# A change to a kernel

A Trainium2 kernel in Tile. Each change is traced through the code before it is run; then its result is given, and at the end why.

## The inputs

From the reference program:

~~~python
kernel_name = 'mk_decoder_preln_d1_seqx_r4_18aae9'
~~~

The reference program's inputs, by name, type and shape:

~~~text
x: float32 [4, 1024, 256]
ctx_1024: float32 [4, 77, 256]
mask_SxS2_ik0: int32 [1024, 77]
L0_attn_w_qkv: float32 [256, 768]
L0_attn_w_out: float32 [256, 256]
L0_xattn_Wq: float32 [256, 256]
L0_xattn_bq: float32 [256]
L0_xattn_Wk: float32 [256, 256]
L0_xattn_bk: float32 [256]
L0_xattn_Wv: float32 [256, 256]
L0_xattn_bv: float32 [256]
L0_xattn_Wo: float32 [256, 256]
L0_xattn_bo: float32 [256]
L0_ffn_clip_x: float32 [1]
L0_ffn_clip_down: float32 [1]
L0_ffn_w_gate: float32 [704, 256]
L0_ffn_w_up: float32 [704, 256]
L0_ffn_w_down: float32 [256, 704]
~~~

## The kernel

This version passes the check below. Parts that the changes do not touch are left out, as marked.

~~~python
from contextlib import ExitStack
import concourse.bass as bass
import concourse.tile as tile
from concourse import mybir
from concourse._compat import with_exitstack
from concourse.masks import make_identity
F32 = mybir.dt.float32
BF16 = mybir.dt.bfloat16
I32 = mybir.dt.int32
I8 = mybir.dt.int8
AF = mybir.ActivationFunctionType
ALU = mybir.AluOpType
AX = mybir.AxisListType
PSUM = bass.MemoryType.PSUM
P = 128
NEG = -1.0e30
QMAX = 127.0
EPS = 1e-5
@with_exitstack
def decoder_layer(
    ctx: ExitStack,
    tc: tile.TileContext,
# ... lines 23 to 41 left out
):
    nc = tc.nc
    B, S, D = x.shape
    SK = ctx_in.shape[1]
    FF = w_gate.shape[0]
    NT = S // P
    NC = D // P
    H, HD, SL = 16, 16, 32
    NP = 2
    NS = 2
    NJ = 4
    NH = 2
    HT = NT // NH
    HS = S // NH
    NF = (FF + P - 1) // P
    FR = [min(P, FF - i * P) for i in range(NF)]
    QSCALE = 1.0 / HD**0.5
    const = ctx.enter_context(tc.tile_pool(name="const", bufs=1))
    xpool = ctx.enter_context(tc.tile_pool(name="xpool", bufs=1))
    fw = ctx.enter_context(tc.tile_pool(name="fw", bufs=1))
    small = ctx.enter_context(tc.tile_pool(name="small", bufs=3))
    xb = [xpool.tile([P, NT, D], F32, name=f"x{b}", tag=f"x{b}") for b in range(B)]
    def load_x(b, hf):
        nc.sync.dma_start(
            out=xb[b][:, hf * HT : (hf + 1) * HT, :],
            in_=x[b, hf * HS : (hf + 1) * HS, :].rearrange("(t p) d -> p t d", p=P),
        )
    w_pool = ctx.enter_context(tc.tile_pool(name="w_pool", bufs=1))
    w_s = w_pool.tile([P, NC, 3 * D], F32, name="w_s")
    wo_s = w_pool.tile([P, NC, D], F32, name="wo_s")
# ... lines 72 to 77 left out
        for hf in range(NH):
            load_x(b, hf)
    ident = const.tile([P, P], F32, name="ident")
    make_identity(nc, ident)
    ident_bf = const.tile([P, P], BF16, name="ident_bf")
    nc.vector.tensor_copy(ident_bf, ident)
    nokey = const.tile([P, 1], F32, name="nokey")
    neghalf = const.tile([P, NT], F32, name="neghalf")
    nc.gpsimd.memset(neghalf, -0.5)
    sig = []
    for i, clip in enumerate((clip_x, clip_down)):
        sg = const.tile([P, 1], F32, name=f"sig{i}")
        nc.scalar.dma_start(out=sg, in_=clip.partition_broadcast(P))
        nc.scalar.activation(sg, sg, AF.Exp, scale=-1.0)
        sig.append(sg)
    def sigmoids():
        for sg in sig:
            nc.vector.tensor_scalar(sg, sg, 1.0, None, ALU.add)
            nc.vector.reciprocal(sg, sg)
    mv3 = const.tile([P, B, NT, 2], F32, name="mv3")
    rs3 = const.tile([P, B, NT], F32, name="rs3")
    xmax = const.tile([P, B * NT], F32, name="xmax")
    wgT = fw.tile([P, NC, FF], BF16, name="wgT")
    wuT = fw.tile([P, NC, FF], BF16, name="wuT")
    wdT = fw.tile([P, NF, D], BF16, name="wdT")
    gsc = fw.tile([P, NF], F32, name="gsc")
    usc = fw.tile([P, NF], F32, name="usc")
    dsc = fw.tile([P, NC], F32, name="dsc")
    dsc_row = fw.tile([P, D], F32, name="dsc_row")
    nc.gpsimd.memset(gsc, 0.0)
    nc.gpsimd.memset(usc, 0.0)
    def begin_rstd(mv):
        n = mv.shape[1]
        ve = small.tile([P, NT], F32, name="ve")[:, :n]
        nc.vector.tensor_scalar(ve, mv[:, :, 1], EPS, None, ALU.add)
        r0 = small.tile([P, NT], F32, name="r0")[:, :n]
        nc.gpsimd.tensor_tensor(r0, ve, neghalf[:, :n], ALU.pow)
        return ve, r0
    def end_rstd(begun, r):
        ve, r0 = begun
        n = ve.shape[1]
        a = small.tile([P, NT], F32, name="nra")[:, :n]
        nc.vector.tensor_tensor(a, r0, r0, ALU.mult)
        c = small.tile([P, NT], F32, name="nrc")[:, :n]
        nc.vector.scalar_tensor_tensor(c, a, -0.5, ve, ALU.mult, ALU.mult)
        nc.vector.scalar_tensor_tensor(r, c, 1.5, r0, ALU.add, ALU.mult)
    class Stats:
        def __init__(self, b, hf, mv, rs):
            self.b, self.t0 = b, hf * HT
            self.mv, self.rs = mv, rs
        def tiles(self, i0, i1, then=False):
            st = small.tile([P, HT, 6], F32, name="bnst")
            for i in range(i0, i1):
                nc.vector.bn_stats(st[:, i, :], xb[self.b][:, self.t0 + i, :])
            for i in range(i0, i1):
                nc.vector.bn_aggr(self.mv[:, i, :], st[:, i, :])
            if then:
                self.begun = begin_rstd(self.mv)
        def end(self):
            end_rstd(self.begun, self.rs)
    with ExitStack() as att:
        att.enter_context(tc.manual_schedule(engines=None))
        wp = att.enter_context(tc.tile_pool(name="wp", bufs=1))
        stage = att.enter_context(tc.tile_pool(name="stage", bufs=2))
        work = att.enter_context(tc.tile_pool(name="work", bufs=2))
        ps_b = att.enter_context(tc.tile_pool(name="ps_b", bufs=8, space=PSUM))
        def bank(name):
            return ps_b.tile([P, 512], F32, name=name, tag="b")
        rows, qrows, onerow = [], [], []
        for o in range(NS):
            m = wp.tile([P, 1], F32, name=f"rows{o}")
            w = wp.tile([P, 1], F32, name=f"onerow{o}")
            for dst, first, n in ((m, o * HD, HD), (w, (1 - o) * HD, 1)):
                at = stage.tile([P, NJ, HD], F32, name="at", tag="at", bufs=4)
# ... lines 152 to 162 left out
            q = wp.tile([P, 1], F32, name=f"qrows{o}")
# ... lines 164 to 167 left out
        ones = wp.tile([1, P], F32, name="ones")
        nc.gpsimd.memset(ones, 1.0)
        f = stage.tile([P, 2, P], F32, name="cb_f", tag="stage")
# ... lines 171 to 180 left out
        cown = wp.tile([P, 2, P], BF16, name="cown")
        nc.vector.tensor_copy(cown, f)
        cboth = wp.tile([P, 2 * P], BF16, name="cboth")
        nc.vector.memset(cboth, 0.0)
        nc.vector.tensor_copy(cboth[:, P:], f[:, 0, :])
        def slot_of(v, h):
            return v.rearrange("p h e -> p (h e)")[:, h * (HD + 1) : h * (HD + 1) + SL]
        vtiles = []
        for i in range(5):
            t = wp.tile([P, 2, H + 1, HD + 1], F32, name=f"vt{i}")
            nc.gpsimd.memset(t, 1.0)
            vtiles.append(t)
        turn = {"v": 0}
        def next_of(key, tiles):
            turn[key] += 1
            return tiles[(turn[key] - 1) % len(tiles)]
        wq_s, wk_s, wv_s = (w_s[:, :, i * D : (i + 1) * D] for i in range(3))
        wq_x = wp.tile([P, NC, D], F32, name="wq_x")
        wo_x = wp.tile([P, NC, D], F32, name="wo_x")
        kx = wp.tile([P, NP, NS, B * SK], F32, name="kx")
        vx = wp.tile([SK, B, H + 1, HD + 1], F32, name="vx")
        mb_n = wp.tile([P, NT, SK], BF16, name="mb_n")
        mb_t = wp.tile([SK, S], BF16, name="mb_t")
        bq_p = wp.tile([P, NP, NS], F32, name="bq_p")
        bk_p = wp.tile([P, NP, NS], F32, name="bk_p")
        bv_r = wp.tile([1, D], F32, name="bv_r")
        bo_b = wp.tile([P, D], F32, name="bo_b")
        def prep_cross():
            wx, cT, raws = {}, [], {}
            def load_biases():
                with nc.allow_non_contiguous_dma(reason="256-element biases"):
                    for name, src in (("q", bq), ("k", bk)):
                        raws[name] = small.tile([P, NP], F32, name="raw_b")
                        nc.sync.dma_start(out=raws[name], in_=src.rearrange("(g p) -> p g", p=P))
                nc.sync.dma_start(out=bv_r, in_=bv.rearrange("(o d) -> o d", o=1))
                nc.sync.dma_start(out=bo_b, in_=bo.partition_broadcast(P))
            def biases():
                for name, dst, by, plus in (("q", bq_p, qrows, None), ("k", bk_p, rows, onerow)):
                    for o in range(NS):
                        nc.vector.tensor_scalar(dst[:, :, o], raws[name], by[o], None, ALU.mult)
                        if plus is not None:
                            nc.vector.tensor_scalar(
                                dst[:, :, o], dst[:, :, o], plus[o], None, ALU.add
                            )
            def transposed(w, name, dst=None):
                def load():
                    raws[name] = stage.tile([P, NC, D], F32, name="raw_w", tag="stage")
                    nc.sync.dma_start(out=raws[name], in_=w.rearrange("(c p) i -> p c i", p=P))
                def turn():
                    wx[name] = dst
                    if dst is None:
                        wx[name] = work.tile([P, NC, D], F32, name=name, tag="wkv", bufs=1)
                    for ic in range(NC):
# ... lines 234 to 240 left out
                        nc.vector.tensor_copy(wx[name][:, ic, :], ps[:, 0:D])
                return [load, turn]
            def load_context():
                raws["c"] = stage.tile([SK, B, D], F32, name="craw", tag="stage")
                nc.sync.dma_start(out=raws["c"], in_=ctx_in.rearrange("b k d -> k b d"))
            def context():
                for c in range(NC):
                    t = work.tile([P, B, SK], F32, name="cT", tag="cT", bufs=2)
                    ps = bank("ps_c")
                    for b in range(B):
                        nc.tensor.transpose(
                            ps[:, b * SK : (b + 1) * SK],
                            raws["c"][:, b, c * P : (c + 1) * P],
                            ident[:SK, :SK],
                        )
                    nc.vector.tensor_copy(t.rearrange("p b k -> p (b k)"), ps[:, : B * SK])
                    cT.append(t)
            def keys():
                for g in range(NP):
                    ps = bank("ps_kx")
                    for c in range(NC):
                        nc.tensor.matmul(
                            ps[:, : B * SK],
                            wx["wk_x"][:, c, g * P : (g + 1) * P],
                            cT[c].rearrange("p b k -> p (b k)"),
                            start=(c == 0),
                            stop=(c == NC - 1),
# ... lines 268 to 277 left out
            def vals(b0, clear=False):
                if clear:
                    nc.gpsimd.memset(vx, 1.0)
                for b in range(b0, b0 + 2):
                    ps = bank("ps_vx")
                    for c in range(NC):
                        nc.tensor.matmul(
                            ps[:SK, :D],
                            cT[c][:, b, :],
                            wx["wv_x"][:, c, :],
                            start=(c == 0),
                            stop=False,
                        )
                    nc.tensor.matmul(ps[:SK, :D], ones[:, :SK], bv_r, start=False, stop=True)
                    nc.vector.tensor_copy(
                        vx[:, b, 0:H, 0:HD], ps[:SK, :D].rearrange("p (h d) -> p h d", d=HD)
                    )
            def load_mask():
                raws["m"] = stage.tile([P, NT, SK], I32, name="mraw", tag="stage")
                nc.sync.dma_start(out=raws["m"], in_=mask.rearrange("(t p) k -> p t k", p=P))
            def mask_bias():
                nc.vector.tensor_scalar(mb_n, raws["m"], 0.0, NEG, ALU.is_equal, ALU.mult)
                best = small.tile([P, NT], F32, name="best")
                nc.vector.tensor_reduce(best, mb_n, AX.X, ALU.max)
                least = raws["l"] = small.tile([P, 1], F32, name="least")
                nc.vector.tensor_reduce(least, best, AX.X, ALU.min)
                nc.vector.tensor_scalar(least, least, -NEG, None, ALU.mult)
                nc.vector.tensor_tensor(least, least, least, ALU.subtract)
                raws["w"] = stage.tile([P, P], F32, name="allones", tag="stage")
                nc.gpsimd.memset(raws["w"], 1.0)
            def mask_T():
                ps = ps_b.tile([P, NT, P], BF16, name="ps_m", tag="b")
                for t in range(NT):
                    nc.tensor.transpose(ps[:SK, t, :], mb_n[:, t, :], ident_bf)
                nc.vector.tensor_copy(mb_t, ps[:SK].rearrange("p t q -> p (t q)"))
                ps = bank("ps_nk")
                nc.tensor.matmul(ps[:, 0:1], raws["w"], raws["l"], start=True, stop=True)
                nc.vector.tensor_copy(nokey, ps[:, 0:1])
            return [
                [load_biases, biases],
                transposed(Wk, "wk_x"),
                [load_context, context],
                [keys],
                transposed(Wv, "wv_x"),
                [lambda: vals(0, True), lambda: vals(2)],
                [load_mask, mask_bias, mask_T],
                transposed(Wq, "wq_x", wq_x),
                transposed(Wo, "wo_x", wo_x),
            ]
        def row_scale(raw, rows, scale_out):
            a = small.tile([P, 1], F32, name="wamax")
            nc.vector.tensor_reduce(a[:rows], raw, AX.X, ALU.max, apply_absolute_value=True)
            nc.vector.tensor_scalar(scale_out, a[:rows], 1.0 / QMAX, None, ALU.mult)
            inv = small.tile([P, 1], F32, name="winv")
            nc.vector.reciprocal(inv[:rows], scale_out)
            return inv
        def quantise_rows(raw, rows, inv, q):
            q8 = small.tile([P, FF], I8, name="w8", bufs=1)[:rows, : raw.shape[1]]
            nc.vector.tensor_scalar(q8, raw, inv[:rows], None, ALU.mult)
            nc.vector.tensor_copy(q, q8)
        def prep_ffn():
            def rows_of(w, dst, sc, f):
                n = FR[f]
                kept = {}
                def load():
                    kept["raw"] = stage.tile([P, D], F32, name="raw_f", tag="stage")
                    nc.sync.dma_start(out=kept["raw"][:n], in_=w[f * P : f * P + n, :])
                def scale():
                    kept["i"] = row_scale(kept["raw"][:n], n, sc[:n, f : f + 1])
                def quant():
                    kept["q"] = stage.tile([P, D], BF16, name="q_f", tag="stage_q")
                    quantise_rows(kept["raw"][:n], n, kept["i"], kept["q"][:n])
                def turn():
                    ps = ps_b.tile([P, NC, P], BF16, name="ps_f", tag="b")
                    for c in range(NC):
                        nc.tensor.transpose(
                            ps[:, c, :n], kept["q"][:n, c * P : (c + 1) * P], ident_bf[:n, :n]
                        )
                    nc.vector.tensor_copy(dst[:, :, f * P : f * P + n], ps[:, :, :n])
                return [load, scale, quant, turn]
            def down(c):
                kept = {}
                def load():
                    kept["raw"] = stage.tile([P, FF], F32, name="raw_d", tag="stage")
                    nc.sync.dma_start(out=kept["raw"], in_=w_down[c * P : (c + 1) * P, :])
                def scale():
                    kept["i"] = row_scale(kept["raw"], P, dsc[:, c : c + 1])
                def quant():
                    kept["q"] = stage.tile([P, FF], BF16, name="q_d", tag="stage_q")
                    quantise_rows(kept["raw"], P, kept["i"], kept["q"])
                    kept["w"] = stage.tile([P, P], F32, name="wide", tag="stage")
                    nc.vector.tensor_copy(kept["w"], dsc[:, c : c + 1].to_broadcast([P, P]))
                def turn():
                    ps = ps_b.tile([P, NF, P], BF16, name="ps_d", tag="b")
                    for f in range(NF):
                        n = FR[f]
                        nc.tensor.transpose(ps[:n, f, :], kept["q"][:, f * P : f * P + n], ident_bf)
                    full = FF // P
                    nc.vector.tensor_copy(
                        wdT[:, :full, c * P : (c + 1) * P], ps[:, :full, :]
                    )
                    if full < NF:
                        n = FR[-1]
                        nc.vector.tensor_copy(wdT[:n, full, c * P : (c + 1) * P], ps[:n, full, :])
                    ps = bank("ps_ds")
                    nc.tensor.transpose(ps[:, :P], kept["w"], ident)
                    nc.vector.tensor_copy(dsc_row[:, c * P : (c + 1) * P], ps[:, :P])
                return [load, scale, quant, turn]
            pieces = []
            for w, dst, sc in ((w_gate, wgT, gsc), (w_up, wuT, usc)):
                for f in range(NF):
                    pieces.append(rows_of(w, dst, sc, f))
            return pieces + [down(c) for c in range(NC)]
        class Job:
            def __init__(self, kind, b):
                self.kind, self.b = kind, b
                self.st = {}
                self.xn, self.xnT, self.vs, self.q, self.k = {}, {}, {}, {}, {}
                self.aN, self.aT, self.mx, self.pts, self.av = {}, {}, {}, {}, {}
        def stats_of(job, hf):
            mv = small.tile([P, HT, 2], F32, name="mv", bufs=6)
            rs = small.tile([P, HT], F32, name="rs", bufs=6)
            job.st[hf] = Stats(job.b, hf, mv, rs)
            return job.st[hf]
        def normed(job, hf, tiles):
            eng = nc.vector if job is jobs[0] else nc.gpsimd
            for i in tiles:
                t = hf * HT + i
                xn = work.tile([P, D], F32, name="xn", tag="xn", bufs=4)
                job.xn[hf, i] = xn
                eng.tensor_scalar(
                    xn,
                    xb[job.b][:, t, :],
                    job.st[hf].mv[:, i, 0:1],
                    job.st[hf].rs[:, i : i + 1],
                    ALU.subtract,
                    ALU.mult,
                )
        def normed_T(job, hf):
            xnT = work.tile([P, NC, HS], F32, name="xnT", tag="xnT", bufs=4)
            for c in range(NC):
                ps = bank("ps_t")
                for i in range(HT):
                    nc.tensor.transpose(
                        ps[:, i * P : (i + 1) * P], job.xn[hf, i][:, c * P : (c + 1) * P], ident
                    )
                if c == 0:
# ... lines 425 to 428 left out
        def add_bias(job, hf):
            xs = xb[job.b][:, hf * HT : (hf + 1) * HT, :]
            nc.gpsimd.tensor_tensor(
                xs, xs, bo_b.unsqueeze(1).to_broadcast([P, HT, D]), ALU.add
            )
# ... lines 434 to 448 left out
        def project(job, g, which, hf):
            out = job.q if which == "q" else job.k
            w = wq_x if job.kind == "X" else (wq_s if which == "q" else wk_s)
            if hf == 0:
                for o in range(NS):
                    out[g, o] = work.tile([P, S], F32, name=which, tag="qk", bufs=8)
# ... lines 455 to 463 left out
            for o in range(NS):
                dst = out[g, o][:, hf * HS : (hf + 1) * HS]
                if job.kind == "X":
                    nc.scalar.activation(
                        dst, ps, AF.Identity, bias=bq_p[:, g, o : o + 1], scale=qrows[o]
                    )
                elif which == "q":
                    nc.scalar.activation(dst, ps, AF.Copy, scale=qrows[o])
                else:
                    nc.scalar.activation(dst, ps, AF.Identity, bias=onerow[o], scale=rows[o])
        def max_bias(job, g, o, u):
            if u == 0:
                job.mx[g, o] = work.tile([P, NJ, NT], F32, name="mx", tag="mx", bufs=3)
            job.nb = banks = [bank("sc_n") for _ in range(NJ)]
            for j in range(NJ):
                if job.kind == "S" and j % 2:
                    continue
                if job.kind == "S":
                    nc.tensor.matmul(
                        banks[j].rearrange("p (i a k) -> p i a k", i=2, a=2)[:, :, 1, :],
                        ident_bf,
                        cown,
                        start=True,
                        stop=True,
                        skip_group_check=True,
                    )
                else:
                    nc.tensor.matmul(
                        banks[j][:, : HT * SK],
                        ident_bf,
                        mb_n[:, u * HT : (u + 1) * HT, :].rearrange("p t k -> p (t k)"),
                        start=True,
                        stop=False,
                    )
        def maxima(job, g, o, u):
            q, mx, banks = job.q[g, o], job.mx[g, o], job.nb
            if job.kind == "S":
                k = job.k[g, o]
                for i in range(2):
                    t = 2 * u + i
                    k0 = max(t - 1, 0)
                    n = (t + 1 - k0) * P
                    for j in range(NJ):
                        r = slice(j * SL, (j + 1) * SL)
                        nc.tensor.matmul(
# ... lines 509 to 511 left out
                            start=j % 2 == 1,
                            stop=True,
                            skip_group_check=True,
                        )
                tiles = 2
            else:
                k = kx[:, g, o, job.b * SK : (job.b + 1) * SK]
                banks = [t[:, : HT * SK] for t in banks]
                for i in range(HT):
                    t = u * HT + i
                    for j in range(NJ):
                        r = slice(j * SL, (j + 1) * SL)
                        nc.tensor.matmul(
                            banks[j][:, i * SK : (i + 1) * SK],
                            q[r, t * P : (t + 1) * P],
                            k[r, :],
                            start=False,
                            stop=(i == HT - 1),
                        )
                tiles = HT
            for j in range(NJ):
                if job.kind == "S" and j % 2:
                    for i in range(2):
                        t = 2 * u + i
                        n = 2 * P if t else P
                        junk = work.tile([P, 2 * P], BF16, name="junk", tag="junk", bufs=1)
                        nc.vector.tensor_tensor_reduce(
                            out=junk[:, 2 * P - n :],
                            in0=banks[j][:, (i + 1) * 2 * P - n : (i + 1) * 2 * P],
                            in1=cboth[:, 2 * P - n :],
                            scale=-1.0,
                            scalar=-NEG,
                            op0=ALU.add,
                            op1=ALU.min,
                            accum_out=mx[:, j, t : t + 1],
                        )
                    continue
                if job.kind == "S" and u == 0:
                    parts = ((0, 1, banks[j][:, P : 2 * P]), (1, 2, banks[j][:, 2 * P :]))
                else:
                    parts = ((tiles * u, tiles * (u + 1), banks[j]),)
                for a, b, scores in parts:
                    nc.vector.tensor_reduce(
                        mx[:, j, a:b],
                        scores.rearrange("p (i k) -> p i k", i=b - a),
                        AX.X,
                        ALU.max,
                        negate=True,
                    )
        def put_maxima(job, g, o):
# ... lines 562 to 565 left out
            mxT = work.tile([NJ * NT, P], F32, name="mxT", tag="mxT", bufs=2)
# ... lines 567 to 573 left out
        def weight_bias(job, g, o, u):
            job.tb = banks = [bank("sc_t") for _ in range(NJ)]
            if job.kind == "X":
                s = slice(u * HS, (u + 1) * HS)
                for j in range(NJ):
                    nc.tensor.matmul(
                        banks[j][:SK], ident_bf[:SK, :SK], mb_t[:, s], start=True, stop=False
                    )
        def weights(job, g, o, u):
            q, banks = job.q[g, o], job.tb
            if job.kind == "S":
                k = job.k[g, o]
                w = 0
                for i in range(2):
                    t = 2 * u + i
                    n = min(2 * P, S - t * P)
                    for j in range(NJ):
                        r = slice(j * SL, (j + 1) * SL)
                        nc.tensor.matmul(
                            banks[j][:, w : w + n],
                            k[r, t * P : (t + 1) * P],
                            q[r, t * P : t * P + n],
                            start=True,
                            stop=True,
                        )
                    w += n
                for j in range(NJ):
                    pt = work.tile([P, 2, 2, P], F32, name="pt", tag="pt", bufs=16)
# ... lines 602 to 614 left out
            else:
                k = kx[:, g, o, job.b * SK : (job.b + 1) * SK]
                s = slice(u * HS, (u + 1) * HS)
                for j in range(NJ):
                    r = slice(j * SL, (j + 1) * SL)
                    nc.tensor.matmul(banks[j][:SK], k[r, :], q[r, s], start=False, stop=True)
                for j in range(NJ):
                    pt = work.tile([SK, HS], F32, name="ptx", tag="pt", bufs=16)
                    nc.scalar.activation(pt, banks[j][:SK], AF.Exp)
                    job.pts[g, o, j, u] = pt
        def weighted_values(job, g, o, hf):
            ps = bank("ps_av")
            heads = [2 * NJ * g + 2 * j + o for j in range(NJ)]
            if job.kind == "S":
                t0 = hf * HT
                for kb in range(max(t0 - 1, 0), t0 + HT):
                    a0, a1 = max(kb, t0), min(kb + 2, t0 + HT)
                    for j in range(NJ):
                        nc.tensor.matmul(
                            ps[j * SL : (j + 1) * SL, (a0 - t0) * P : (a1 - t0) * P],
                            slot_of(job.vs[kb // 2][:, kb % 2], heads[j]),
                            job.pts[g, o, j, kb // 2][:, kb % 2, a0 - kb : a1 - kb, :],
                            start=(kb == max(t0 - 1, 0)),
                            stop=True,
                            skip_group_check=True,
                        )
            else:
                for j in range(NJ):
                    nc.tensor.matmul(
                        ps[j * SL : (j + 1) * SL, :],
                        slot_of(vx[:, job.b], heads[j]),
                        job.pts[g, o, j, hf],
                        start=True,
                        stop=True,
                    )
            job.av[g, o, hf] = work.tile([P, HS], F32, name="o_sb", tag="o_sb", bufs=1)
            nc.vector.transpose(job.av[g, o, hf], ps)
        def normalise(job, g, o, hf, tail):
            if o == 0:
                job.aN[g, hf] = work.tile([P, HS], F32, name="aN", tag="aN", bufs=2)
            on = job.av[g, o, hf].rearrange("p (s e) -> p s e", e=SL)
            rec = small.tile([P, HS // SL, 1], F32, name="rec")
# ... lines 657 to 664 left out
        def by_features(job, g, o, hf):
            if o == NS - 1:
                if g == 0:
                    job.aT[hf] = work.tile([P, NC, HS], F32, name="aT", tag="aT", bufs=3)
                nc.vector.transpose(job.aT[hf][:, g, :], job.aN[g, hf])
        def out_project(job, hf, t2):
# ... lines 671 to 684 left out
            nc.vector.tensor_tensor(xs, xs, ps, ALU.add)
        def third_max(b, hf, big):
            ts = slice(b * NT + hf * HT, b * NT + (hf + 1) * HT)
            nc.vector.tensor_tensor(
                xmax[:, ts], big, rs3[:, b, hf * HT : (hf + 1) * HT], ALU.mult
            )
        def third_norm(b, hf, slot):
            ts = slice(hf * HT, (hf + 1) * HT)
            st = Stats(b, hf, mv3[:, b, ts, :], rs3[:, b, ts])
            minus = small.tile([P, HT, 1], F32, name="minus")
            big = small.tile([P, HT], F32, name="big", bufs=4)
            far = {}
            def mean():
                nc.vector.tensor_scalar(minus, st.mv[:, :, 0:1], -1.0, None, ALU.mult)
            def spread(i0, i1):
                for i in range(i0, i1):
                    far[i] = work.tile([P, D], F32, name="far", tag="far", bufs=2)
                    nc.scalar.activation(
                        far[i], xb[b][:, hf * HT + i, :], AF.Abs, bias=minus[:, i, :]
                    )
            def largest(i0, i1):
                for i in range(i0, i1):
                    nc.vector.tensor_reduce(big[:, i : i + 1], far[i], AX.X, ALU.max)
            for i, (cost, fns) in enumerate(
                (
                    (1.1, [lambda: st.tiles(0, 2)]),
                    (1.2, [lambda: st.tiles(2, HT, True), mean]),
                    (0.2, [st.end, lambda: after.append(lambda: spread(0, 2))]),
                    (0.7, [lambda: largest(0, 2), lambda: after.append(lambda: spread(2, HT))]),
                    (0.8, [lambda: largest(2, HT), lambda: third_max(b, hf, big)]),
                )
            ):
                def piece(fns=fns):
                    for fn in fns:
                        fn()
                aside(slot + i, slot + i + 3, cost, piece)
        last_norm = {}
        def third_norm_of(b, hf, t2):
            i = hf * HT + 2 * t2
            if i == 0:
                last_norm["ve"] = small.tile([P, NT], F32, name="ve3", bufs=1)
                last_norm["r0"] = small.tile([P, NT], F32, name="r3", bufs=1)
                last_norm["ends"] = small.tile([P, 2, NT], F32, name="ends", bufs=1)
            ve, r0, ends = (last_norm[k] for k in ("ve", "r0", "ends"))
            st = small.tile([P, HT, 6], F32, name="bnst")
            for k in range(2):
                nc.vector.bn_stats(st[:, k, :], xb[b][:, i + k, :])
            for k in range(2):
                nc.vector.bn_aggr(mv3[:, b, i + k, :], st[:, k, :])
            if t2 == HT // 2 - 1:
                ts = slice(hf * HT, (hf + 1) * HT)
                nc.vector.tensor_scalar(ve[:, ts], mv3[:, b, ts, 1], EPS, None, ALU.add)
                nc.gpsimd.tensor_tensor(r0[:, ts], ve[:, ts], neghalf[:, :HT], ALU.pow)
            for which, op in enumerate((ALU.max, ALU.min)):
                nc.vector.tensor_reduce(
                    ends[:, which, i : i + 2], xb[b][:, i : i + 2, :], AX.X, op
                )
            if i == NT - 2:
                nc.vector.tensor_tensor(
                    ends,
                    ends,
                    mv3[:, b, :, 0].unsqueeze(1).to_broadcast([P, 2, NT]),
                    ALU.subtract,
                )
                big = small.tile([P, NT], F32, name="big8", bufs=1)
                nc.vector.scalar_tensor_tensor(
                    big, ends[:, 1, :], -1.0, ends[:, 0, :], ALU.mult, ALU.max
                )
                end_rstd((ve, r0), rs3[:, b, :])
                nc.vector.tensor_tensor(
                    xmax[:, b * NT : (b + 1) * NT], big, rs3[:, b, :], ALU.mult
                )
        jobs = [Job(k, int(b)) for k, b in ("S0", "S1", "S2", "X0", "S3", "X1", "X2", "X3")]
        units, starts = [], {}
        for job in jobs:
            for g in range(NP):
                for o in range(NS):
                    starts[job, g, o] = len(units)
                    n = NT // 2 if job.kind == "S" else NH
                    units += [(job, g, o, u) for u in range(n)]
        LEAD = 5
        N = len(units)
        first, last = -LEAD - 2, N + 8
        tasks = []
        beside = []
        values_of, added, puts, early, late = {}, {}, {}, {}, {}
        after = []
        def task(a, by, cost, fn, *args):
            tasks.append((a, by, len(tasks), cost, fn, args))
        def aside(a, by, cost, fn, *args):
            beside.append((a, by, len(beside), cost, fn, args))
        def next_in(queue, slot, spent, cap):
            ready = [t for t in queue if t[0] <= slot]
            if not ready:
                return None
            t = min(ready, key=lambda t: t[1:3])
            if t[1] > slot and spent and spent + t[3] > cap:
                return None
            queue.remove(t)
            return t
        def project_all(job, g, hf, *when):
            for which, (a, by) in zip(("q", "k") if job.kind == "S" else ("q",), when):
                task(a, by, 1.0, project, job, g, which, hf)
        for j, job in enumerate(jobs):
            S_ = job.kind == "S"
            t0 = starts[job, 0, 0]
            n0 = t0 - LEAD
            m = NT // 2 if S_ else NH
            sts = [stats_of(job, hf) for hf in range(NH)] if j == 0 else None
            if j == 0:
                for hf in range(NH):
                    sts[hf].tiles(0, HT, True)
                    sts[hf].end()
                    normed(job, hf, range(HT))
            for hf in range(NH):
                if j == 0:
                    task(first, first + hf, 0.6, normed_T, job, hf)
                    by = first + 1 + 2 * hf
                    project_all(job, 0, hf, (first, by), (first, by))
                else:
                    st = stats_of(job, hf)
                    there = first if S_ else added[job.b, hf] + 1
                    alone = t0 > starts[jobs[6], 0, 0]
                    if S_:
                        at = n0 - 12 + 5 * hf
                    elif alone:
                        at = max(n0 - 8 + 3 * hf, there)
                    else:
                        at = n0 - 12 + 5 * hf
                        if job is jobs[6]:
                            at = n0 - 11 + 4 * hf
                    assert at >= there
                    aside(at, at, 1.1, st.tiles, 0, 2)
                    aside(at + 1, at + 1, 1.2, st.tiles, 2, HT, True)
                    aside(at + 2, at + 2, 0.2, st.end)
                    if alone:
                        early.setdefault(at + 3, []).append((normed, (job, hf, range(HT))))
                        at += 4
                    else:
                        for i in range(2):
                            early.setdefault(at + 3 + i, []).append(
                                (normed, (job, hf, (2 * i, 2 * i + 1)))
                            )
                        at += 6
                    task(at, at, 0.6, normed_T, job, hf)
                    if not S_:
                        late.setdefault(at, []).append((add_bias, (job, hf)))
                    if S_:
                        by = n0 - 2 + 3 * hf
                        project_all(job, 0, hf, (max(at, t0 - 8), by), (max(at, t0 - 8), by + 1))
                    else:
                        project_all(job, 0, hf, (at, n0 - 1 + hf))
                g = NP - 1
                n = starts[job, g, 0] - LEAD
                if S_:
                    a = t0 if j else first
# ... lines 841 to 843 left out
            for g in range(NP):
                for o in range(NS):
                    tau = starts[job, g, o]
                    puts.setdefault(tau + m - LEAD, []).append((job, g, o))
                    for hf in range(NH):
                        at = tau + (hf + 1) * m // NH + 1
                        values_of.setdefault(at, []).append((job, g, o, hf))
            if S_:
                for t2 in range(NT // 2):
                    a, by = ((-3, -1), (-1, 1), (3, 3), (4, 4))[t2]
                    task(t0 + a, t0 + by, 1.0, values, job, t2)
            then = jobs[j + 1].kind if j + 1 < len(jobs) else ""
            for hf in range(NH):
                end = tau + (hf + 1) * m // NH + 2
                for t2 in range(HT // 2):
                    if S_ and then == "S":
                        by = end + 5 + 2 * t2 + hf
                    elif S_ and job.b < B - 1:
                        by = end + 2 + 2 * t2
                    elif then == "S":
                        by = end + 4 + t2 + hf
                    else:
                        by = end + t2 + (then == "X")
                    task(end, by, 1.0, out_project, job, hf, t2)
                added[job.b, hf] = by
        x0 = starts[jobs[3], 0, 0] - LEAD
        aside(4, 6, 0.3, sigmoids)
        for i, piece in enumerate(prep_cross()):
            at = 5 + 3 * i
            for k, fn in enumerate(piece):
                task(at + k, at + k, 0.3, fn)
        for i, (load, scale, quant, put) in enumerate(prep_ffn()):
            at = starts[jobs[2], 0, 0] - 1 + 4 * i
            aside(at, at, 0.0, load)
            aside(at + 1, at + 2, 1.0, scale)
            aside(at + 3, at + 4, 1.0, quant)
            task(at + 5, at + 6, 0.2, put)
        for slot in range(first, last):
            now = units[slot] if 0 <= slot < N else None
            ahead = units[slot + LEAD] if 0 <= slot + LEAD < N else None
            for fn, args in early.get(slot, ()):
                fn(*args)
            tail = slot >= N - LEAD
            for args in values_of.get(slot, ()):
                weighted_values(*args)
                normalise(*args, tail)
                if not tail or slot > N:
                    by_features(*args)
            spent = 0.0
            cap = 1.35 if now and ahead else 2.3
            while t := next_in(tasks, slot, spent, cap):
                spent += t[3]
                fn, args = t[4:]
                fn(*args)
                if fn is out_project:
                    job, hf, t2 = args
                    if job.kind == "X":
                        if slot >= N:
                            third_norm_of(job.b, hf, t2)
                        elif t2 == HT // 2 - 1:
                            third_norm(job.b, hf, slot)
            spent = 0.0
            while t := next_in(beside, slot, spent, 1.2):
                spent += t[3]
                t[4](*t[5])
            if tail and slot <= N:
                for args in values_of.get(slot, ()):
                    by_features(*args)
            for args in puts.get(slot, ()):
                put_maxima(*args)
            if ahead:
# ... lines 915 to 918 left out
            if now:
                if not (ahead and now[0].kind == "X"):
                    weight_bias(*now)
                weights(*now)
            for fn, args in late.get(slot, ()):
                fn(*args)
            while after:
                after.pop(0)()
        assert not tasks and not beside, (tasks, beside)
    with ExitStack() as ffn:
        ffn.enter_context(tc.manual_schedule(engines=None))
        fp = ffn.enter_context(tc.tile_pool(name="fp", bufs=1))
        gate = ffn.enter_context(ExitStack())
        fwk = gate.enter_context(tc.tile_pool(name="fwk", bufs=3))
        ps_f = ffn.enter_context(tc.tile_pool(name="ps_f", bufs=8, space=PSUM))
        warm = small.tile([P, 1], F32, name="warm")
        nc.scalar.activation(warm, mv3[:, B - 1, NT - 1, 0:1], AF.Silu)
        def act_scale(maxima, sg, name):
            col = small.tile([P, 1], F32, name="gcol")
            nc.vector.tensor_reduce(col, maxima, AX.X, ALU.max)
            wide = fp.tile([P, P], F32, name=f"gwide_{name}")
            nc.vector.tensor_copy(wide, col.to_broadcast([P, P]))
            ps = ps_f.tile([P, P], F32, name="ps_gm", tag="b")
            nc.tensor.transpose(ps, wide, ident)
            top = small.tile([P, 1], F32, name="gtop")
            nc.vector.tensor_reduce(top, ps, AX.X, ALU.max)
            scale = fp.tile([P, 1], F32, name=f"s_{name}")
            nc.vector.tensor_scalar(scale, top, sg, 1.0 / QMAX, ALU.mult, ALU.mult)
            inv = fp.tile([P, 1], F32, name=f"i_{name}")
            nc.vector.reciprocal(inv, scale)
            return scale, inv
        sx, ix = act_scale(xmax, sig[0], "x")
        ax = fp.tile([P, B, NT], F32, name="ax")
        nc.vector.tensor_scalar(ax, rs3, ix, None, ALU.mult)
        cx = fp.tile([P, B, NT], F32, name="cx")
        nc.vector.scalar_tensor_tensor(cx, mv3[:, :, :, 0], -1.0, ax, ALU.mult, ALU.mult)
        hT = fp.tile([P, NF, B * S], F32, name="hT")
        NB = B * S // HS
        hmax = fp.tile([P, NB - 1 + NF // 2], F32, name="hmax")
        class Input:
            def __init__(self, n):
                self.b, self.hf = divmod(n, NH)
                self.v = fwk.tile([P, HT, D], I8, name="v")
                self.q = fwk.tile([P, HT, D], BF16, name="xq")
            def quantise(self, i0, i1, eng=None):
                for i in range(i0, i1):
                    t = self.hf * HT + i
                    a, c = ax[:, self.b, t : t + 1], cx[:, self.b, t : t + 1]
                    v, src = self.v[:, i, :], xb[self.b][:, t, :]
                    if eng is None:
                        nc.scalar.activation(v, src, AF.Identity, bias=c, scale=a)
                    else:
                        eng.tensor_scalar(v, src, a, c, ALU.mult, ALU.add)
            def widen(self, i0, i1, eng):
                eng.tensor_copy(self.q[:, i0:i1, :], self.v[:, i0:i1, :])
            def turn(self, i0, i1):
                if not hasattr(self, "ps"):
                    self.ps = ps_f.tile([P, NC, HS], BF16, name="ps_x", tag="b")
                for i in range(i0, i1):
                    for c in range(NC):
                        nc.tensor.transpose(
                            self.ps[:, c, i * P : (i + 1) * P],
                            self.q[:, i, c * P : (c + 1) * P],
                            ident_bf,
                        )
            def take(self):
                self.T = fwk.tile([P, NC, HS], BF16, name="xqT")
                nc.scalar.copy(self.T, self.ps)
        def gate_up(n, xqT, steps):
            s = slice(n * HS, (n + 1) * HS)
            for f in range(NF):
                r = FR[f]
                fs = slice(f * P, f * P + r)
                pg = ps_f.tile([P, HS], F32, name="pg", tag="b")
                pu = ps_f.tile([P, HS], F32, name="pu", tag="b")
# ... lines 994 to 998 left out
                act = fwk.tile([P, HS], F32, name="act", bufs=5)
                nc.scalar.activation(act[:r], pg[:r], AF.Silu, scale=gsc[:r, f : f + 1])
                nc.vector.scalar_tensor_tensor(
                    hT[:r, f, s], pu[:r], usc[:r, f : f + 1], act[:r], ALU.mult, ALU.mult
                )
                if n == NB - 1 and f % 2:
                    nc.vector.tensor_reduce(
                        hmax[:, n + f // 2 : n + f // 2 + 1],
                        hT[:, f - 1 : f + 1, s],
                        AX.XY,
                        ALU.max,
                        apply_absolute_value=True,
                    )
                for step in steps.get(f, ()):
                    step()
            if n < NB - 1:
                nc.vector.tensor_reduce(
                    hmax[:, n : n + 1], hT[:, :, s], AX.XY, ALU.max, apply_absolute_value=True
                )
        def rows_out(t0):
            b, t = divmod(t0, NT)
            return out[b, t * P : (t + 2) * P, :].rearrange("(t p) d -> p t d", p=P)
        for t0 in range(0, B * NT - 4, 4):
            nc.sync.dma_start(out=rows_out(t0), in_=xb[t0 // NT][:, t0 % NT : t0 % NT + 2, :])
# ... lines 1023 to 1033 left out
        for n in range(NB):
# ... lines 1035 to 1037 left out
            def at(f, fn, *args):
                steps.setdefault(f, []).append(lambda: fn(*args))
            if n == 0:
                at(0, ins[1].quantise, 2, HT)
                at(1, ins[1].widen, 0, HT, nc.gpsimd)
            if n + 2 < NB:
                ins.append(Input(n + 2))
                at(2, ins[n + 2].quantise, 0, 2)
                at(3, ins[n + 2].quantise, 2, HT)
# ... lines 1047 to 1052 left out
        fwk = ffn.enter_context(tc.tile_pool(name="fwd", bufs=2))
        sh, ih = act_scale(hmax, sig[1], "h")
        def quantised_h(t0, nt, step):
            q8 = fwk.tile([P, NF, nt * P], I8, name="h8", tag=f"h8{nt}", bufs=2)
            q = fwk.tile([P, NF, nt * P], BF16, name="hq", tag=f"hq{nt}", bufs=2)
            for i in range(0, nt, step):
                s = slice(i * P, (i + step) * P)
                nc.scalar.activation(
                    q8[:, :, s],
                    hT[:, :, (t0 + i) * P : (t0 + i + step) * P],
                    AF.Copy,
                    scale=ih,
                )
                nc.vector.tensor_copy(q[:, :, s], q8[:, :, s])
            return q
        def down(q, t0, nt):
            for t2 in range(nt // 2):
                po = ps_f.tile([P, 2, D], F32, name="po", tag="b")
# ... lines 1071 to 1082 left out
                y = fwk.tile([P, 2, D], F32, name="y", bufs=6)
# ... lines 1084 to 1093 left out
        ahead = []
        for i, (t0, nt) in enumerate(parts):
            ahead.append((quantised_h(t0, nt, nt if i else 1), t0, nt))
            if i == 0:
                nc.vector.tensor_scalar(dsc_row, dsc_row, sh, nokey, ALU.mult, ALU.add)
            if len(ahead) == 2:
                down(*ahead.pop(0))
        down(*ahead.pop(0))
_INS = [
    "x",
# ... lines 1104 to 1121 left out
_OUTS = [((4, 1024, 256), "float32")]
def kernel(**inputs):
# ... lines 1124 to 1130 left out
    for name in _INS:
        a = _np.ascontiguousarray(inputs[name])
        arrays[f"in_{name}_dram"] = a
        args.append(
            nc.dram_tensor(
# ... lines 1136 to 1138 left out
    for i, (shape, dtype) in enumerate(_OUTS):
        dt = _mybir.dt.from_np(_np.dtype(dtype))
        args.append(nc.dram_tensor(f"out_{i}_dram", shape, dt, kind="ExternalOutput").ap())
    with _tile.TileContext(nc) as tc:
        decoder_layer(tc, *args)
    r = _run(nc, [arrays], core_ids=[0])
    return r.results[0]["out_0_dram"]
~~~

## The check

Each version is built for the chip and then run in the instruction-level simulator with its race detector on. The run must end, and the outputs must be finite and agree with the reference within bounds. A version can fail by a data race, a semaphore race, a deadlock, NaN or inf, wrong values, a read of memory that it has not written, or a refusal by the build. The simulator fills memory that was never written with NaN and refuses most reads of bytes that still belong to an earlier tile. Tile gives a tile its slot at its first write; tiles of one tag take their slots in the order in which the code first writes them, while other ready work may be reordered; a deadlock over slots is found when the kernel is built.

## Change 1, to the kernel above

~~~diff
--- before.py
+++ after.py
@@ -534,7 +534,7 @@
                     for i in range(2):
                         t = 2 * u + i
                         n = 2 * P if t else P
-                        junk = work.tile([P, 2 * P], BF16, name="junk", tag="junk", bufs=1)
+                        junk = work.tile([P, 2 * P], BF16, name="junk", tag="junk", bufs=2)
                         nc.vector.tensor_tensor_reduce(
                             out=junk[:, 2 * P - n :],
                             in0=banks[j][:, (i + 1) * 2 * P - n : (i + 1) * 2 * P],
@@ -698,7 +698,7 @@
                 nc.vector.tensor_scalar(minus, st.mv[:, :, 0:1], -1.0, None, ALU.mult)
             def spread(i0, i1):
                 for i in range(i0, i1):
-                    far[i] = work.tile([P, D], F32, name="far", tag="far", bufs=2)
+                    far[i] = work.tile([P, D], F32, name="far", tag="xn", bufs=4)
                     nc.scalar.activation(
                         far[i], xb[b][:, hf * HT + i, :], AF.Abs, bias=minus[:, i, :]
                     )
@@ -709,15 +709,15 @@
                 (
                     (1.1, [lambda: st.tiles(0, 2)]),
                     (1.2, [lambda: st.tiles(2, HT, True), mean]),
-                    (0.2, [st.end, lambda: after.append(lambda: spread(0, 2))]),
-                    (0.7, [lambda: largest(0, 2), lambda: after.append(lambda: spread(2, HT))]),
-                    (0.8, [lambda: largest(2, HT), lambda: third_max(b, hf, big)]),
+                    (0.2, [st.end, lambda: after.append(lambda: spread(0, HT))]),
+                    (1.3, [lambda: largest(0, HT), lambda: third_max(b, hf, big)]),
                 )
             ):
                 def piece(fns=fns):
                     for fn in fns:
                         fn()
-                aside(slot + i, slot + i + 3, cost, piece)
+                at = slot + i + (i > 2)
+                aside(at, at + (i < 2) + (i > 2), cost, piece)
         last_norm = {}
         def third_norm_of(b, hf, t2):
             i = hf * HT + 2 * t2
@@ -809,10 +809,10 @@
                         at = n0 - 12 + 5 * hf
                     elif alone:
                         at = max(n0 - 8 + 3 * hf, there)
+                    elif job is jobs[6]:
+                        at = n0 - 11 + 4 * hf
                     else:
                         at = n0 - 12 + 5 * hf
-                        if job is jobs[6]:
-                            at = n0 - 11 + 4 * hf
                     assert at >= there
                     aside(at, at, 1.1, st.tiles, 0, 2)
                     aside(at + 1, at + 1, 1.2, st.tiles, 2, HT, True)
@@ -866,18 +866,17 @@
                         by = end + t2 + (then == "X")
                     task(end, by, 1.0, out_project, job, hf, t2)
                 added[job.b, hf] = by
-        x0 = starts[jobs[3], 0, 0] - LEAD
         aside(4, 6, 0.3, sigmoids)
         for i, piece in enumerate(prep_cross()):
             at = 5 + 3 * i
             for k, fn in enumerate(piece):
                 task(at + k, at + k, 0.3, fn)
         for i, (load, scale, quant, put) in enumerate(prep_ffn()):
-            at = starts[jobs[2], 0, 0] - 1 + 4 * i
+            at = starts[jobs[2], 0, 0] - 1 + 3 * i
             aside(at, at, 0.0, load)
-            aside(at + 1, at + 2, 1.0, scale)
-            aside(at + 3, at + 4, 1.0, quant)
-            task(at + 5, at + 6, 0.2, put)
+            aside(at + 1, at + 3, 1.0, scale)
+            aside(at + 3, at + 5, 1.0, quant)
+            task(at + 6, at + 7, 0.2, put)
         for slot in range(first, last):
             now = units[slot] if 0 <= slot < N else None
             ahead = units[slot + LEAD] if 0 <= slot + LEAD < N else None
~~~

### Trace

1. The hunks, in order.
 - `junk`: `bufs=1` becomes 2. Tag `junk`, 512 B more per partition.
 - `spread`: `far` moves from its own tag with two buffers to tag `xn` with four, the tag that `normed` writes.
 - `third_norm`: five pieces become four. `spread(0, HT)` writes four `far` tiles and one later piece runs `largest(0, HT)`. The window constants change.
 - The `jobs[6]` branch becomes an `elif`.
 - `x0` goes. The `prep_ffn` spacing is 3 instead of 4, with new windows for scale, quant and put. Tags `stage`, `stage_q`, `winv` and PSUM tag `b` are touched.

2. `junk`. It is a BF16 [128, 256] tile, written by `tensor_tensor_reduce` and never read. A second buffer removes a wait and adds no reader. The separate `far` tag gives back 2 x 1024 B, and `xn` tiles are also [P, D] F32, so tag `xn` does not grow. Space falls.

3. The `elif`. `alone` is `t0 > starts[jobs[6], 0, 0]`. Units: S0 0, S1 16, S2 32, X0 48, S3 56, X1 72, X2 80, X3 88, N = 96. X2 has t0 = 80, so `alone` is false, and at = 64 and 68 before and after. Nothing changes. `x0` has no printed reader.

4. `prep_ffn`, first trip: at = 31. The last `prep_cross` piece starts at slot 29 and ends at 30, so the `stage` users do not cross. Piece i loads at L, scales by L+3, quantises by L+5, and turns in L+6..L+7. Could load i+2 overwrite a raw tile still needed? It comes at L+6. `next_in` always takes a task whose `by` has come, so quant i is already written. Could quant i+2 (from L+9) need the `stage_q` tile of turn i? Turn i is out by L+7. At L+3 both scale and quant may be ready; `min` on `t[1:3]` picks scale first. `winv` has three buffers and at most two are pending.

5. `prep_ffn`, the `down` pieces, which also write `wide` in `stage`. At L+3 the load of the second piece (`by` L+3) precedes the quant of the first (`by` L+5). Order: raw_d0, raw_d1, wide0, wide1. wide0 takes raw_d0's slot after `quantise_rows` has read it, in the same piece. wide1 is written in L+6..L+8, after raw_d1's last read. The last gate/up quant is out by L+2, before raw_d1. This closes.

6. `third_norm` windows. Let T be the slot where the `t2 == 1` output projection runs. Piece 0 is [T, T+1], piece 1 [T+1, T+2], piece 2 [T+2, T+2], and piece 3 has at = T+4, by = T+5. `mean` and `begin_rstd` precede `st.end`, since piece 1 sorts first at T+2. `spread` is appended to `after` and runs at the end of T+2. `far`, `minus` and `rs3` are all written before they are read. Values are right if everything runs.

7. Tag `xn` has four buffers. Its old users from X1 on:
 - X1 (n0 = 67): at = 55 and 60. `normed` at 58, 59 with `normed_T` at 61; `normed` at 63, 64 with `normed_T` at 66.
 - X2: 67, 68 to 70; then 71, 72 to 74.
 - X3: 78 to 79; 81 to 82.
 These groups of four never overlap. Each `normed_T` of these groups is written before the next `normed`.

8. Where does X0's `far` group fall? X0 has tau = 54, so `end` is 57 and 58, and the next job is S: `by = end + 4 + t2 + hf` gives 61, 62 for half 0 and 63, 64 for half 1. So T lies between 57 and 64. Four `far` tiles are live from the end of T+2 to at least T+4. The gaps in step 7 up to slot 71 are 61 to 63, 66 to 67 and 70 to 71, none long enough. Every possible T overlaps an `xn` group, so some first write precedes, in code, the last read of the tiles whose slots it needs.

9. Which T is likely? In slots 56 to 60 the queue holds S3's `values` tasks (by 57, 59, 60) and S3's second-group projections, whose windows are left out. At 61 `normed_T` (0.6) and the first output projection are due and pass the 1.35 cap. The second then falls at 62, and half 1's at 63 and 64. With T = 62, `spread(0, HT)` is written at the end of slot 64, when X1's four `xn` tiles of 63 and 64 are live. Their last readers are the PE transposes of slot 66.

10. Is that only a stall, since Activation can wait on PE? Follow what PE needs first. Everything here is under `tc.manual_schedule(engines=None)`. Scalar's stream holds the `far` activations, then the work of slot 65. At 65 the output projections are gone and X1's `project` (from 61, due 66) is next. Its PSUM bank is emptied by `nc.scalar.activation(dst, ps, AF.Identity, ...)`, behind the blocked `far` write.

11. Banks in slot 65, eight of tag `b`: `ps_av` (values_of for tau = 60, hf 1 is slot 65), the projection bank, four `sc_n`, four `sc_t`. That is ten. In rotation, `sc_t` number 3 reuses `ps_av`'s bank and number 4 the projection's. The last waits for the scalar copy of step 10. PE then cannot go on to slot 66's transposes. The cycle is: `far` write waits for `normed_T`, PE is before `normed_T` waiting for a bank, and the bank waits for the scalar engine behind `far`. The Trainium skill states that ScalarE is strict FIFO and that MATMULs stay in program order.

12. Correction of scope: if a bank comes from any free slot instead of by rotation, that particular cycle may open, and lines 915 to 918 that order the bank calls are left out. Other inversions remain. X1's two T are due 83 and 84, so the second `spread` (end of 86) may precede the first `largest` (from 87), again eight tiles in four slots. For X0 half 1, T = 64: `far` is written at the end of 66 and read at 68 or 69, while X2's `normed` at 67 and 68 on gpsimd wants those slots. `begin_rstd` at 69 also uses gpsimd, and `st.end` on Vector waits for it at 70; `largest` is due before that.

13. Races and NaN. Slot reuse is tracked by Tile, which orders write after release. No buffer is read without its writer, and no new operand form appears. Data faults close.

14. Weighing. `prep_ffn`, `junk` and the `elif` hold. The `xn` sharing makes slot demands run against code order for X0 whatever T is, and for the probable T the wait closes into a cycle through PSUM tag `b`. The expected failure is a deadlock over slots found at build. What remains open is how far the builder lets other work pass a blocked first write and how banks are handed out.

Verdict before the run: it deadlocks (chance of passing: 35 in 100).

### Result

The version deadlocked.

~~~text
DeadlockException: Deadlock detected!
Tile xn_5831 (needed by I-5832, InstTensorScalarPtr from kernel.py::408) is waiting for a slot of tag 'xn' (without tag= or offset=, a tile's tag is its name) of pool 'work' (bufs=4); all of that tag's slots are held by far_5823, far_5825, far_5827, far_5829.
If the tiles on a line above must be live at the same time, raise bufs= for their tag or give some of them another tag.
  line 1141, in kernel: with _tile.TileContext(nc) as tc:
~~~

## Trying a fix

Steps 8 and 12 found it: `far_5823`, `far_5825`, `far_5827` and `far_5829` hold all four `xn` slots, while `xn_5831`, first written by I-5832 in `normed`, waits for `largest`, written later. The numbering puts `normed` right behind the spread, unlike step 9's order.

~~~diff
--- before.py
+++ after.py
@@ -698,6 +698,7 @@
                 nc.vector.tensor_scalar(minus, st.mv[:, :, 0:1], -1.0, None, ALU.mult)
             def spread(i0, i1):
+                pair = work.tile([P, i1 - i0, D], F32, name="far", tag="wkv", bufs=1)
                 for i in range(i0, i1):
-                    far[i] = work.tile([P, D], F32, name="far", tag="xn", bufs=4)
+                    far[i] = pair[:, i - i0, :]
                     nc.scalar.activation(
                         far[i], xb[b][:, hf * HT + i, :], AF.Abs, bias=minus[:, i, :]
@@ -710,6 +711,19 @@
                     (1.1, [lambda: st.tiles(0, 2)]),
                     (1.2, [lambda: st.tiles(2, HT, True), mean]),
-                    (0.2, [st.end, lambda: after.append(lambda: spread(0, HT))]),
-                    (1.3, [lambda: largest(0, HT), lambda: third_max(b, hf, big)]),
+                    (
+                        0.2,
+                        [
+                            st.end,
+                            lambda: after.extend(
+                                (
+                                    lambda: spread(0, 2),
+                                    lambda: largest(0, 2),
+                                    lambda: spread(2, HT),
+                                    lambda: largest(2, HT),
+                                )
+                            ),
+                        ],
+                    ),
+                    (1.3, [lambda: third_max(b, hf, big)]),
                 )
             ):
~~~

Tag `wkv` serves only `wk_x` and `wv_x`, last read near slot 21; a pair of `far` tiles has exactly its 2048 B, so space does not grow. Each pair is now read before the next is written, even when two halves' windows overlap, as step 12 feared, and `xn` is left to `normed`. `third_max` still follows every `largest`. The open risk is the `prep_ffn` spacing, whose left-out neighbours could hide another slot wait; that seems small. Chance of passing: 86 in 100.

The patched version passed the check.

The run confirms that the reported wait is gone and that no other hid behind it in the check; the patched version was not run on a chip. It cures the fault: `far` leaves `xn`, and each pair's `largest` is written right after its `spread`. It gives up the sharing with `xn` and the separate later piece for `largest`. Neither hunk was tested alone. That `wkv` has no other user, and when it is last read, is taken from the printed lines alone.

## Why change 1 failed

One tag's slots are handed out in code order, by the stated Tile rule. Once tiles moved onto a shared tag fill its slots, that tag's next first write waits for the last reader of one of them. Before the change `far` had its own tag with two buffers, so `normed` never waited for a slot that a `far` tile held. The message names no other wait, and what kept `largest` from releasing a slot is not shown.

On a chip. The build stops while the instructions are being ordered, so no program exists and nothing reaches a chip.

The trace in hindsight. Right outcome, partly wrong cause. Step 8 decided it: slot demands on `xn` run against code order.
Steps 10 and 11 take the wrong direction, and with step 9 they lean on a guessed T and left-out lines. The numbers in the message would fit T = 64 for half 1, and do not by themselves refute step 9's T = 62 for half 0. Step 10's "behind the blocked `far` write" does not fit the message, where the `far` tiles hold the slots and the write in `normed` waits. Step 14's "closes into a cycle through PSUM tag `b`" has no support in it.
Step 12 has the right direction for T = 64. Its other inversion, eight X1 tiles in four slots, was not tested by itself; the patched version excludes it, since each pair is read in code before the next is written.

To carry over. When a tile moves onto a tag that other work already uses, find each first write of that tag that needs a slot still held by a new or an older tile, and check that the last reader which frees the slot waits neither for that write nor for work that must come after it.
